# A change to a kernel

A Trainium2 kernel in raw Bass. Each change is traced through the code before it is run; then its result is given, and at the end why.

## The inputs

From the reference program:

~~~python
kernel_name = 'mk_seq_postln_d1_jaxref_r4_9f0d09'
~~~

The reference program's inputs, by name, type and shape:

~~~text
L0_attn_query: float32 [16, 512, 256]
L0_attn_wq: float32 [256, 256]
L0_attn_wk: float32 [256, 256]
L0_attn_wv: float32 [256, 256]
L0_attn_wo: float32 [256, 256]
L0_attn_Aq: float32 [256, 8]
L0_attn_Bq: float32 [8, 256]
L0_attn_Av: float32 [256, 8]
L0_attn_Bv: float32 [8, 256]
L0_ffn_W_exp: float32 [256, 1024]
L0_ffn_b_exp: float32 [1024]
L0_ffn_up_weights: float32 [10, 512, 2, 2]
L0_ffn_up_bias: float32 [1024]
L0_ffn_down_weights: float32 [10, 512, 2, 2]
L0_ffn_W_con: float32 [1024, 256]
L0_ffn_b_con: float32 [256]
L0_ffn_down_bias: float32 [256]
~~~

## The kernel

This version passes the check below. Parts that the changes do not touch are left out, as marked.

~~~python
import concourse.bass as bass
from concourse import mybir
from contextlib import ExitStack
FP32 = mybir.dt.float32
BF16 = mybir.dt.bfloat16
F32R = mybir.dt.float32r
ALU = mybir.AluOpType
ACT = mybir.ActivationFunctionType
AX = mybir.AxisListType
B, T, D = 16, 512, 256
H, DH = 16, 16
HID = 1024
P = 128
NT = T // P
KD = D // P
NHT = HID // P
GH = 4
NG = H // GH
UG = 5
NU = NG * UG
LEAD = 8
R = 8
HP = H // 2
GP = GH // 2
ROWS = P // 2
NK = 3 * DH
NM = 2
EPS = 1e-5
LORA = 4.0
SCALE = 0.25
STAGES_IN = 7
STAGES_X = 3
NPAIR = HID // 2
DMA = 16
SETUP_UNITS = (
# ... lines 36 to 41 left out
SCALED = {"XU": "XUA", "XD": "XDA"}
def finish():
    y, z = B - 2, B - 1
    def all_of(kind, b, *ns):
        return [(kind, b, n) for n in ns]
    def second(b, n):
        return [("W2B", b, n), ("W2E", b, n)]
# ... lines 49 to 64 left out
def steps(i, static):
    if static and i >= B:
        return finish() if i == B else []
    out = []
    def put(kind, b, n=0, top=B):
        if not static or 0 <= b < top:
            out.append((kind, b, n))
    def gemm(kind, b, n):
        put(kind, b, n)
        if kind == "W2":
            put("W2B", b, n)
            put("W2E", b, n)
        if kind in ("MT", "PV"):
            put({"MT": "MOUT", "PV": "OE"}[kind], b, n)
    def early(p):
        if p == 0:
            put("FILL", i, 3)
            if static and i == -1:
                gemm("QK", 0, 0)
            gemm("QK", i + 1, 1)
            for n in range(5, 8):
                gemm("W1", i - 2, n)
        elif p == 1:
            put("PV", i - 1, 3)
            gemm("MT", i, 1)
            put("OE", i - 1, 3)
            gemm("QK", i + 1, 2)
            put("HIGH", i + 1, 0)
            put("LOW", i + 1, 0)
            put("RAW", i - 1, 3)
            put("MROW", i, 1)
            put("QKH", i + 1, 0)
            put("BIAS", i - 2, 0)
        elif p == 2:
            gemm("QK", i + 1, 3)
            put("QKL", i + 1, 0)
            if not static or i >= 0:
                gemm("V", i + 1, 0)
            put("HI", i - 2, 1)
        elif p == 3:
            put("HIGH", i + 1, 1)
            put("LOW", i + 1, 1)
            if static and i == -1:
                gemm("V", 0, 0)
            gemm("V", i + 1, 1)
            put("LO", i - 2, 2)
            put("LO", i - 2, 3)
            put("RCP", i - 1, 1)
            put("REC", i - 1, 1)
            put("QKH", i + 1, 1)
            gemm("W2", i - 2, 0)
            gemm("W2", i - 2, 1)
            put("RB", i - 1, 1)
            put("BIAS", i - 2, 1)
            put("XRES", i - 1, 1)
        elif p == 4:
            put("QKL", i + 1, 1)
            gemm("PV", i, 0)
            gemm("MT", i, 2)
            put("ON", i - 1, 1)
            put("MROW", i, 2)
            put("FILL", i + 1, 0)
            put("RAW", i, 0)
        elif p == 5:
            gemm("WO", i - 1, 0)
            put("LNS", i - 1, 0)
            gemm("WO", i - 1, 1)
        elif p == 6:
            put("W2", i - 2, 2)
            put("W2B", i - 2, 2)
            gemm("MT", i, 3)
            put("W2E", i - 2, 2)
            gemm("W2", i - 2, 3)
            put("LNA", i - 1, 0)
            put("MROW", i, 3)
        elif p == 7:
            gemm("PV", i, 1)
            put("FILL", i + 1, 1)
            put("RAW", i, 1)
            gemm("XT", i - 1, 0)
            gemm("XT", i - 1, 1)
        elif p == 8:
            put("SMOC", i, 0)
            for n in range(4):
                gemm("W1", i - 1, n)
        else:
            gemm("W1", i - 1, 4)
            gemm("QK", i + 2, 0)
            gemm("MT", i + 1, 0)
            put("MROW", i + 1, 0)
            gemm("PV", i, 2)
            put("RCP", i, 0)
            put("REC", i, 0)
            put("RB", i, 0)
    def between(p):
        if p == 6:
            put("LNB", i - 1, 0)
            put("LNB", i - 1, 1)
    def late(p):
        if p == 0:
            put("ROPE", i + 1, 0)
            put("GE", i - 2, 1)
        elif p == 1:
            put("XRES", i - 1, 0)
            put("VC", i)
        elif p == 2:
            put("ROPE", i + 1, 1)
            put("SMOC", i - 1, 1)
        elif p == 4:
            put("LNS", i - 2, 2)
            put("XTL", i + 2, 0, B + 1)
        elif p == 5:
            put("LNS", i - 1, 1)
        elif p == 6:
            put("XHI", i + 2, 0, B + 1)
        elif p == 7:
            put("LNS", i - 2, 3)
            put("FILL", i + 1, 2)
        elif p == 8:
            if not static or i < B - 1:
                put("GE", i - 1, 0)
        elif p == 9:
            put("RAW", i, 2)
            put("LNB", i - 2, 2)
            put("LNB", i - 2, 3)
            put("OUT", i - 2)
            if not static or i < B - 1:
                put("HI", i - 1, 0)
    def last(p):
        if p == 0:
            put("LO", i - 2, 1)
        elif p == 2:
            put("ON", i - 1, 0)
        elif p == 7:
            put("XLO", i + 2, 0, B + 1)
        elif p == 8:
            put("LNA", i - 2, 1)
        elif p == 9:
            if not static or i < B - 1:
                put("LO", i - 1, 0)
    for p in range(NU // 2):
        early(p)
        for when, at, kind, first, count in SETUP_UNITS:
# ... lines 208 to 221 left out
        for when, at, kind, first, count in SETUP_UNITS:
# ... lines 223 to 226 left out
ST_BANK = [m % 4 for m in range(2 * NU)]
ST_BEFORE = [max(k - 2 * NU * (k >= m) for k in range(2 * NU) if ST_BANK[k] == ST_BANK[m])
             for m in range(2 * NU)]
PER = {"PV": NG, "QK": 4, "V": 2, "MT": NG, "WO": 2, "XT": KD, "W1": NHT, "W2": NT, "UM": NHT, "UT": 4, "DM": NHT}
RING = 4
def tiles(order):
    return [(kind, b, n, r) for kind, b, n in order if kind in PER or kind == "S" for r in range(1 + (kind == "S"))]
SHARED = [(kind, b - 5, n, r) for kind, b, n, r in tiles(steps(5, True))]
TURN = [(kind, n) for kind, _, n, _ in SHARED].index(("W1", 1)) + 1
BANK = {(kind, n, r): (k + (-len(SHARED) % RING) * (k >= TURN)) % RING for k, (kind, _, n, r) in enumerate(SHARED)}
EARLY = sum((tiles(steps(i, True)) for i in (-1, 0, 1)), [])
FIRST = {tile: (k - len(EARLY)) % RING for k, tile in enumerate(EARLY)}
HELD = {"W2B": "W2", "W2E": "W2", "OE": "PV"}
def bank(kind, b, n, r=0):
    kind = HELD.get(kind, kind)
    if isinstance(b, int) and (kind, b, n, r) in FIRST:
        return FIRST[kind, b, n, r]
    return BANK[kind, n, r]
def layer(nc, xT_d, x_d, wqk_d, wv_d, lora_d, wo_d, wexpT_d, upin_d, dnin_d, wx_d, bx_d, wcon_d,
          bout_d, cs_d, ident_d, mask_d, out_d):
    ctx = ExitStack()
    with ctx:
        def sb(name, shape, dt=FP32):
            return ctx.enter_context(nc.sbuf_tensor(name, shape, dt))
        def pb(name, shape, dt=FP32):
            return ctx.enter_context(nc.psum_tensor(name, shape, dt))
        def sem(name):
            return ctx.enter_context(nc.semaphore(name))
# ... lines 255 to 257 left out
        xT_hi = sb("xT_hi", [P, KD, T], F32R)
        xT_lo = sb("xT_lo", [P, KD, T], F32R)
# ... lines 260 to 272 left out
        with ExitStack() as before_g_hi0:
            setup = before_g_hi0.enter_context(nc.sbuf_tensor("setup", [P, P + 32], FP32))
        g_hi0 = sb("g_hi0", [P, NHT // 2, T], F32R)
        with ExitStack() as before_g_lo:
            gact = before_g_lo.enter_context(nc.sbuf_tensor("gact", [P, NHT, T], FP32))
# ... lines 278 to 280 left out
        wqk_hi = sb("wqk_hi", [P, KD, 4 * P], F32R)
        wqk_lo = sb("wqk_lo", [P, KD, 4 * P], F32R)
        wv_hi = sb("wv_hi", [P, KD, D], F32R)
        wv_lo = sb("wv_lo", [P, KD, D], F32R)
# ... lines 285 to 287 left out
        bias_out = sb("bias_out", [P, D])
        gbias = sb("gbias", [P, NHT])
        ident = sb("ident", [P, P])
        eye = sb("eye", [P, ROWS], BF16)
        maskb = sb("maskb", [P, 2, P], BF16)
# ... lines 293 to 301 left out
        with ExitStack() as before_w2:
            win_dn = before_w2.enter_context(nc.sbuf_tensor("win_dn", [P, 2, HID], FP32))
# ... lines 304 to 311 left out
        wqk = pT[:, 0, :].rearrange("p (k c) -> p k c", k=KD)
        wv = pT[:, 1, 0:KD * D].rearrange("p (k c) -> p k c", k=KD)
        lora = pT[0:R, 2, :].rearrange("p (a c) -> p a c", a=4)
        mask = pT[:, 3, 0:2 * P]
        b_out = pT[:, 3, T:2 * T].rearrange("p (a c) -> p a c", a=2)
# ... lines 317 to 326 left out
        qk_scr = nc.dram_tensor("qk_scr", (B, 2, 3, DH, H, T), FP32, kind="Internal").ap()
        o_scr = nc.dram_tensor("o_scr", (B, NG, P, T), FP32, kind="Internal").ap()
        m_scr = nc.dram_tensor("m_scr", (B, NG, NM, GH * NT, P), FP32, kind="Internal").ap()
        r_scr = nc.dram_tensor("r_scr", (B, 2, 8, T), FP32, kind="Internal").ap()
# ... lines 331 to 338 left out
        xh_done, xl_done, x1h_done = sem("xT_hi_done"), sem("xT_lo_done"), sem("x1T_hi_done")
# ... lines 340 to 355 left out
        c_in, wx_in, c_ready = sem("c_in"), sem("wx_in"), sem("c_ready")
        w_in = [sem("wqk_in"), sem("wv_in")]
        lo_in, cs_in, wz_in = sem("lora_in"), sem("cos_in"), sem("w_con_in")
        we_in = [sem(f"w_exp{k}_in") for k in range(2)]
        lora_mm, lora_add = sem("lora_mm"), sem("lora_add")
# ... lines 361 to 365 left out
        w_hi, w_lo = sem("w_hi"), sem("w_lo")
# ... lines 367 to 369 left out
        FILLN = 4 * DMA
        N_WX = 2
        block = ctx.enter_context(nc.Block())
        def each(eng, one):
            for i in (-1, 0, 1, 2):
                for s in steps(i, True):
                    one(s)
            with eng.Fori(3, B - 1) as i:
                for s in steps(i, False):
                    one(s)
            for i in (B - 1, B, B + 1):
                for s in steps(i, True):
                    one(s)
        def rotates_on(b):
            return nc.vector if isinstance(b, int) and b == 0 else nc.gpsimd
        def rotate(eng, b, n):
            eng.wait_ge(evac["QK"], 4 * b + 2 * n + 2)
            eng.tensor_tensor(rot[:, n, 0, :], rot[:, n, 0, :], rope_in[:, 0, :], ALU.subtract)
            eng.tensor_tensor(rot[:, n, 1, :], rot[:, n, 1, :], rope_in[:, 1, :], ALU.add)\
                .then_inc(rope_done, 1)
        def high_of(b, n):
            return x1T_hi if isinstance(b, int) and (b, n) == (0, 1) else rot_hi[:, :, :]
        def lows_on(b, j):
            return nc.vector if j > 1 or (isinstance(b, int) and b >= B - 2) else nc.gpsimd
        def low_parts(eng, b, j):
            half, part = j // 2, slice(2 * (j % 2), 2 * (j % 2) + 2)
            g = gact[:, 2 * j:2 * j + 2, :]
            eng.wait_ge(ghi_done, 4 * b + j + 1)
            eng.tensor_tensor(g_lo[:, 2 * j:2 * j + 2, :], g, g_hi[half][:, part, :].bitcast(FP32), ALU.subtract)\
               .then_inc(glo_done[half], 1)
        def rot_low(eng, b, n):
            eng.wait_ge(high_done, 2 * b + n + 1)
            eng.tensor_tensor(rot[:, n, :, :], rot[:, n, :, :], high_of(b, n).bitcast(FP32),
                              ALU.subtract).then_inc(low_done, 1)
        def x_low(eng, b):
            eng.wait_ge(xh_done, b + 1)
            eng.tensor_tensor(xT_lo[:, :, :], xT[:, :, :], xT_hi[:, :, :].bitcast(FP32),
                              ALU.subtract).then_inc(xl_done, 1)
        def wait(eng, s, value):
            if isinstance(value, int) and value <= 0:
                return
            eng.wait_ge(s, value)
        def hold(eng, s, value):
            if isinstance(value, int):
                wait(eng, s, value)
            else:
                eng.wait_ge(s, value)
                eng.sem_inc(passed[eng], 1)
        @block.sync
        def _(sp):
# ... lines 420 to 422 left out
            sp.dma_start(cs[:, :, :], cs_d).then_inc(cs_in, DMA)
            sp.dma_start(ident[:, :], ident_d).then_inc(c_in, DMA)
            sp.dma_start(mask, mask_d).then_inc(c_in, DMA)
            sp.dma_start(wo[:, :, :], wo_d.rearrange("(k p) c -> p k c", p=P)).then_inc(c_in, DMA)
            sp.dma_start(w_x[:, :, :, :, :], wx_d).then_inc(wx_in, DMA)
            sp.dma_start(b_x[:, :, :], bx_d).then_inc(wx_in, DMA)
            sp.dma_start(b_out, bout_d.partition_broadcast(P)).then_inc(c_in, DMA)
            def one(step):
                kind, b, n = step
# ... lines 432 to 478 left out
                elif kind == "MROW":
                    hold(sp, mrow_out, DMA * (NG * b + n + 1))
                    for r in range(2):
                        sp.dma_start(q_st[ROWS * r + NK:ROWS * r + NK + NM, GP * n:GP * n + GP, :].bitcast(FP32),
                                     m_scr[b, n, :, GP * NT * r:GP * NT * (r + 1), :]
                                     .rearrange("a (x t) q -> a x (t q)", x=GP)).then_inc(mrow_in, DMA)
# ... lines 485 to 499 left out
                elif kind == "RB":
                    hold(sp, rec_out, DMA * (2 * b + n + 1))
                    hold(sp, on_done, 2 * b)
                    if n == 0:
                        hold(sp, xl_done, min(b + 3, B + 1) if isinstance(b, int) else b + 3)
                    sp.dma_start(r_b[:, n, :],
                                 r_scr[b, n, :, :].unsqueeze(1).broadcast_to([8, DH, T]))\
# ... lines 507 to 509 left out
                    sp.dma_start(out_d[b, :, :].rearrange("(a p) c -> p a c", p=P), y[:, :, :])\
                      .then_inc(out_sent, DMA)
            each(sp, one)
            sp.wait_ge(out_sent, DMA * B)
        @block.tensor
        def _(pe):
            pe.wait_ge(lo_in, DMA)
            for n in range(2 * KD):
                w, k = n // KD, n % KD
                pe.matmul(ps_lora[n], lora[:, w, k * P:(k + 1) * P], lora[:, 2 + w, :],
                          start=True, stop=True).then_inc(lora_mm, 1)
            pe.wait_ge(lora_add, KD)
            pe.wait_ge(w_lo, 1)
            def mm3(out, w, x, low=None):
                n = len(w[0])
                for j, (a, c) in enumerate(((0, 0), (1, 0), (0, 1))):
                    if c and low:
                        pe.wait_ge(*low)
                    for k in range(n):
                        mm = pe.matmul(out, w[a][k], x[c][k], start=(j == 0 and k == 0),
                                       stop=(j == 2 and k == n - 1))
                return mm
            last = [None] * RING
            def evacuated(kind, b, n, r):
                if kind == "S":
                    wait(pe, max_done, 2 * (NU * b + n) + r + 1)
                elif kind == "W1":
                    wait(pe, evac_w1[n % 2], NHT // 2 * b + n // 2 + 1)
                else:
                    wait(pe, evac[kind], PER[kind] * b + n + 1)
            def one(step):
                kind, b, n = step
                pm = ps_m[:, bank(kind, b, n), :] if kind in PER or kind in HELD else None
                for r in range(2 if kind == "S" else int(kind in PER)):
                    k = bank(kind, b, n, r)
                    if last[k]:
                        evacuated(*last[k])
                    last[k] = (kind, b, n, r)
                if kind == "QK":
                    pe.wait_ge(xl_done, b + 1)
                    mm = mm3(pm,
                             [[w[:, k, n * P:(n + 1) * P] for k in range(KD)] for w in (wqk_hi, wqk_lo)],
                             [[x[:, k, :] for k in range(KD)] for x in (xT_hi, xT_lo)])
                    mm.then_inc(done["QK"], 1)
                elif kind == "V":
                    if isinstance(b, int) and b == 0:
                        pe.wait_ge(lora_add, 2 * KD)
                        pe.wait_ge(w_lo, 2)
                    for j in range(2):
                        ts = slice((2 * n + j) * P, (2 * n + j + 1) * P)
                        mm = mm3(pm[:, j * D:(j + 1) * D],
                                 [[x[:, k, ts] for k in range(KD)] for x in (xT_hi, xT_lo)],
                                 [[w[:, k, :] for k in range(KD)] for w in (wv_hi, wv_lo)])
                    mm.then_inc(done["V"], 1)
                elif kind == "S":
                    g, u = n // UG, n % UG
                    if u == 0:
                        pe.wait_ge(fill[g], FILLN * (b + 1))
                    scores = [ps_m[:, bank(kind, b, n, r), :] for r in range(2)]
                    def s_mm(r, off, x, qt, start):
                        rows, pr = slice(ROWS * r, ROWS * r + NK), GP * g + x
                        return pe.matmul(scores[r][:, off:off + (qt + 1) * P],
                                         q_st[rows, pr, qt * P:(qt + 1) * P],
                                         k_st[rows, pr, 0:(qt + 1) * P], start=start, stop=False,
                                         skip_group_check=True)
                    if u == GH:
                        for x in range(GP):
                            for r in range(2):
                                s_mm(r, 2 * P * x, x, 1, x == 0)
                    elif u % 2 == 0:
                        for r in range(2):
                            s_mm(r, 0, u // 2, 3, True)
                    else:
                        for r in range(2):
                            s_mm(r, 0, u // 2, 2, True)
                        for r in range(2):
                            s_mm(r, 3 * P, u // 2, 0, False)
                    for half in range(2):
                        for r in range(2):
                            rows = slice(ROWS * r, ROWS * (r + 1))
                            if u < GH and u % 2 == 0:
                                c = 3 * P + ROWS * half
                                o, e = scores[r][:, c:c + ROWS], eye[rows, :]
                            else:
                                blocks = scores[r].rearrange("p (x c) -> p x c", c=P)
                                blocks = blocks[:, 1:4:2, :] if u == GH else blocks[:, 2:4, :]
                                o = blocks[:, :, ROWS * half:ROWS * (half + 1)]
                                e = eye[rows, :].unsqueeze(1).broadcast_to([ROWS, 2, ROWS])
                            mm = pe.matmul(o, maskb[rows, half, :], e, start=False, stop=True,
                                           skip_group_check=True)
                            if half:
                                mm.then_inc(s_done, 1)
                elif kind == "ST":
# ... lines 603 to 606 left out
                    def t_mm(r, off, x, kt, start):
                        rows, pr = slice(ROWS * r, ROWS * r + NK + NM), GP * g + x
                        return pe.matmul(ps_t[:, ST_BANK[2 * n + r], off:off + (NT - kt) * P],
                                         k_st[rows, pr, kt * P:(kt + 1) * P],
                                         q_st[rows, pr, kt * P:T], start=start, stop=True,
                                         skip_group_check=True)
# ... lines 613 to 626 left out
                elif kind == "MT":
                    pe.wait_ge(max_done, 2 * (NU * b + UG * (n + 1)))
                    pe.transpose(pm[0:GH * NT, 0:P], m_raw[:, n % 2, :, :, :].rearrange("p r x t -> p (r x t)"),
                                 ident[:, :]).then_inc(done["MT"], 1)
                elif kind == "PV":
                    pe.wait_ge(vcopy, b + 1)
# ... lines 633 to 663 left out
                elif kind in ("W2", "W2B"):
# ... lines 665 to 674 left out
                    for k in ks:
                        mm = pe.matmul(pm[:, 0:D], g_lo[:, NHT // 2 * half + k, cols],
                                       w2_hi[:, NHT // 2 * half + k, :],
                                       start=False, stop=(half == 1 and k == NHT // 2 - 1))
                    if half:
                        mm.then_inc(done["W2"], 1)
# ... lines 681 to 690 left out
                elif kind == "UT":
# ... lines 692 to 694 left out
                    for t in range(4):
                        mm = pe.transpose(pm[:, t * P:(t + 1) * P],
                                          tile_up[4 * half + t][:, k * P:(k + 1) * P], ident[:, :])
                    mm.then_inc(done["UT"], 1)
                elif kind == "DM":
# ... lines 700 to 709 left out
                    last[BANK[kind, n, r]] = (kind, b + i - 1, n, r)
                for s in steps(i, False):
                    one(s)
            for kind, b, n, r in SHARED[-2 * RING:]:
                last[BANK[kind, n, r]] = (kind, b + B - 2, n, r)
            for i in (B - 1, B, B + 1):
                for s in steps(i, True):
                    one(s)
        @block.scalar
        def _(act):
            act.dma_start(wqk, wqk_d.rearrange("(k p) c -> p k c", p=P)).then_inc(w_in[0], DMA)
            act.dma_start(wv, wv_d.rearrange("(k p) c -> p k c", p=P)).then_inc(w_in[1], DMA)
            act.wait_ge(xT_in, DMA)
            act.activation(xT_hi[:, :, :], xT[:, :, :], ACT.Copy).then_inc(xh_done, 1)
            for half, cols in enumerate((slice(0, HID - NHT * 2), slice(HID - NHT * 2, 2 * HID - NHT * 2))):
                act.dma_start(win[0][half][:, 0:cols.stop - cols.start], upin_d[:, cols])\
                   .then_inc(win_in[0][half], DMA)
            act.wait_ge(lora_add, KD)
            act.activation(wqk_hi[:, :, :], wqk, ACT.Copy).then_inc(w_hi, 1)
            act.wait_ge(lora_add, 2 * KD)
            act.activation(wv_hi[:, :, :], wv, ACT.Copy).then_inc(w_hi, 1)
            def one(step):
                kind, b, n = step
                pm = ps_m[:, bank(kind, b, n), :] if kind in PER or kind in HELD else None
                if kind == "ST":
                    g, u = n // UG, n % UG
                    if u in (0, GH):
                        wait(act, done["PV"], NG * b + g - int(u == 0))
                    for r in range(2):
                        slot, half = (2 * GH, r) if u == GH else (GH * (g % 2) + 2 * (u // 2) + r, u % 2)
                        act.wait_ge(st_done, 2 * (NU * b + n) + r + 1)
                        act.activation(pT[:, slot, half * T:(half + 1) * T],
                                       ps_t[:, ST_BANK[2 * n + r], :],
                                       ACT.Exp, scale=SCALE).then_inc(exp_done, 1)
                elif kind == "OE" and n < NG - 1:
                    act.wait_ge(done["PV"], NG * b + n + 1)
                    wait(act, raw_out, DMA * (NG * b + n))
                    act.activation(o_raw[:, :], pm, ACT.Copy).then_inc(evac["PV"], 1)
                elif kind == "V":
                    act.wait_ge(done["V"], 2 * b + n + 1)
                    wait(act, vcopy, b)
                    act.activation(v_new[:, 2 * n:2 * n + 2, :].rearrange("p a c -> p (a c)"),
                                   pm, ACT.Copy).then_inc(evac["V"], 1)
                elif kind == "VC":
                    wait(act, done["PV"], NG * b)
                    act.wait_ge(evac["V"], 2 * b + 2)
                    act.wait_ge(pool_c, 1)
                    act.activation(v_aug[:, :, :, 0:DH],
                                   v_new[:, :, :].rearrange("p a (h d) -> p a h d", h=H), ACT.Copy)\
                       .then_inc(vcopy, 1)
                elif kind == "HIGH":
                    act.wait_ge(rope_done, 2 * b + n + 1)
                    if not (isinstance(b, int) and b == 0):
                        act.wait_ge(qkh_out, 2 * DMA * (2 * b + n))
                        act.wait_ge(low_done, 2 * b + n)
                    act.activation(high_of(b, n), rot[:, n, :, :], ACT.Copy).then_inc(high_done, 1)
                elif kind == "XT":
                    act.wait_ge(done["XT"], 2 * b + n + 1)
                    wait(act, done["W2"], NT * b)
                    act.activation(x1T_hi[:, n, :], pm, ACT.Copy).then_inc(x1h_done, 1)
                elif kind == "UT":
                    k, half = n // 2, n % 2
                    act.wait_ge(done["UT"], n + 1)
                    act.activation(w1_hi[:, k, T * half:T * (half + 1)], pm, ACT.Copy)\
                       .then_inc(w1h_done, 1)
                elif kind == "UM":
                    act.wait_ge(done["UM"], n + 1)
                    act.activation(b_x[:, 0, n:n + 1], pm[:, D:D + 1], ACT.Copy).then_inc(bb, 1)
                    act.activation(tile_up[n], pm[:, 0:D], ACT.Copy).then_inc(evac["UM"], 1)
                elif kind == "DM":
                    act.wait_ge(done["DM"], n + 1)
                    act.activation(w2_hi[:, n, :], pm[:, 0:D], ACT.Copy).then_inc(w2h_done, 1)
                elif kind in ("XUA", "XDA"):
                    k = int(kind == "XDA")
                    if not n and not k:
                        act.wait_ge(evac["UM"], NHT)
                    first, second, st, p = pair((tile_up, tile_dn)[k], k, n)
                    if n > 1:
                        act.wait_ge(bx[k], 2 * (n - 1))
                    elif k:
                        act.wait_ge(wz_in, DMA)
                        act.wait_ge(bx[0], 2 * (11 + n))
                    elif not n:
                        act.wait_ge(bf[1], STAGES_IN - 1)
                    for x, tile in enumerate((second, first)):
                        act.activation(tmp_x[:, n % 2, x, :], tile, ACT.Copy,
                                       scale=w_x[:, k, st, 1 + x, p:p + 1]).then_inc(bt[k], 1)
                elif kind == "XHI":
                    act.wait_ge(xT_in, DMA * (b + 1))
                    act.wait_ge(done["QK"], 4 * b)
                    act.wait_ge(done["V"], 2 * b)
                    act.activation(xT_hi[:, :, :], xT[:, :, :], ACT.Copy).then_inc(xh_done, 1)
                elif kind == "W1" and n % 2 == 0:
                    act.wait_ge(done["W1"], NHT * b + n + 1)
                    act.activation(gact[:, n, :], pm, ACT.Identity, bias=gbias[:, n:n + 1])\
# ... lines 805 to 810 left out
                elif kind == "HI":
                    act.wait_ge(gelu_done, 2 * b + n + 1)
                    wait(act, done["W2"], NT * b)
                    for j in range(2):
                        k = NHT // 2 * n + 2 * j
                        act.activation(g_hi[n][:, 2 * j:2 * j + 2, :], gact[:, k:k + 2, :], ACT.Copy)\
                           .then_inc(ghi_done, 1)
            each(act, one)
        @block.vector
        def _(dve):
            def lora_in(n):
                dve.wait_ge(w_in[n // KD], DMA)
                dst = (wqk, wv)[n // KD][:, n % KD, 0:D]
                dve.wait_ge(lora_mm, n + 1)
                dve.scalar_tensor_tensor(out=dst, in0=ps_lora[n], scalar=LORA, in1=dst,
                                         op0=ALU.mult, op1=ALU.add).then_inc(lora_add, 1)
            for n in range(KD):
                lora_in(n)
            dve.wait_ge(xh_done, 1)
            dve.tensor_tensor(xT_lo[:, :, :], xT[:, :, :], xT_hi[:, :, :].bitcast(FP32), ALU.subtract)\
               .then_inc(xl_done, 1)
            dve.wait_ge(w_hi, 1)
            dve.tensor_tensor(wqk_lo[:, :, :], wqk, wqk_hi[:, :, :].bitcast(FP32), ALU.subtract).then_inc(w_lo, 1)
            for n in range(KD, 2 * KD):
                lora_in(n)
            dve.wait_ge(w_hi, 2)
            dve.tensor_tensor(wv_lo[:, :, :], wv, wv_hi[:, :, :].bitcast(FP32), ALU.subtract).then_inc(w_lo, 1)
            dve.wait_ge(c_in, DMA * 4)
            dve.tensor_tensor(bias_out[:, :], b_out[:, 1, :], b_out[:, 0, :], ALU.add).then_inc(c_ready, 1)
            for r in range(2):
                rows = slice(ROWS * r, ROWS * (r + 1))
                ins = dve.tensor_copy(eye[rows, :], ident[rows, rows])
            ins.then_inc(c_ready, 1)
            dve.tensor_copy(maskb[:, :, :], mask.rearrange("p (h q) -> p h q", h=2)).then_inc(c_ready, 1)
            dve.wait_ge(cs_in, DMA)
            def one(step):
                kind, b, n = step
                pm = ps_m[:, bank(kind, b, n), :] if kind in PER or kind in HELD else None
                if kind == "S":
                    g, u = n // UG, n % UG
                    if u == 0:
                        wait(dve, done["MT"], NG * b + g - 1)
                    for r in range(2):
                        scores = ps_m[:, bank(kind, b, n, r), :]
                        dve.wait_ge(s_done, 2 * (NU * b + n) + r + 1)
                        if u == GH:
                            ins = dve.tensor_reduce(m_raw[:, g % 2, r, :, 1],
                                                    scores.rearrange("p (x c) -> p x c", x=GP),
                                                    AX.X, ALU.max, negate=True)
                        else:
                            for off, qt in ((0, 3),) if u % 2 == 0 else ((0, 2), (3 * P, 0)):
                                ins = dve.tensor_reduce(m_raw[:, g % 2, r, u // 2, qt:qt + 1],
                                                        scores[:, off:off + (qt + 1) * P],
                                                        AX.X, ALU.max, negate=True)
                        ins.then_inc(max_done, 1)
                elif kind == "QK":
                    dve.wait_ge(done["QK"], 4 * b + n + 1)
                    odd = n % 2
                    if odd:
                        wait(dve, rope_done, 2 * b + n // 2)
                        products = rope_in[:, :, :]
                    else:
                        if n == 0:
                            wait(dve, qkl_out, 2 * DMA * b)
                        products = rot[:, n // 2, :, :]
                    dve.tensor_tensor(products[:, 0, :], pm, cs[:, odd, :], ALU.mult)
                    dve.tensor_tensor(products[:, 1, :], pm, cs[:, 1 - odd, :], ALU.mult)\
                       .then_inc(evac["QK"], 1)
                elif kind == "ROPE" and rotates_on(b) == nc.vector:
                    rotate(dve, b, n)
                elif kind == "MT":
                    dve.wait_ge(done["MT"], NG * b + n + 1)
                    wait(dve, mrow_out, DMA * (NG * b + n))
                    turned = pm[0:GH * NT, 0:P]
                    dve.tensor_copy(m_row[:, 0, :].bitcast(F32R), turned).then_inc(mhi_done, 1)
                    dve.wait_ge(mhi_done, NG * b + n + 1)
                    dve.tensor_tensor(m_row[:, 1, :], turned, m_row[:, 0, :], ALU.subtract)\
                       .then_inc(evac["MT"], 1)
                elif kind == "XT":
                    dve.wait_ge(x1h_done, 2 * b + n + 1)
                    dve.tensor_tensor(x1T_lo[:, n, :], pm, x1T_hi[:, n, :].bitcast(FP32),
                                      ALU.subtract).then_inc(evac["XT"], 1)
                elif kind == "OE" and n == NG - 1:
                    dve.wait_ge(done["PV"], NG * b + n + 1)
                    wait(dve, raw_out, DMA * (NG * b + n))
# ... lines 896 to 900 left out
                elif kind == "WO":
                    dve.wait_ge(done["WO"], 2 * b + n + 1)
                    dve.wait_ge(xres_in[n], DMA * (b + 1))
                    rows = x_res[:, 2 * n:2 * n + 2, :].rearrange("p a c -> p (a c)")
                    dve.tensor_tensor(rows, pm, rows, ALU.add).then_inc(evac["WO"], 1)
                elif kind == "W1" and n % 2:
                    dve.wait_ge(done["W1"], NHT * b + n + 1)
                    dve.tensor_scalar(gact[:, n, :], pm, gbias[:, n:n + 1], None, ALU.add)\
                       .then_inc(evac_w1[1], 1)
                elif kind == "W2E":
                    dve.wait_ge(done["W2"], NT * b + n + 1)
                    dve.wait_ge(x1b_done, 2 * b + n // 2 + 1)
                    dve.tensor_tensor(y[:, n, :], pm[:, 0:D], y[:, n, :], ALU.add)\
                       .then_inc(evac["W2"], 1)
                elif kind == "LNS":
# ... lines 916 to 918 left out
                    for t in (2 * half, 2 * half + 1):
                        ins = dve.bn_stats(stats[:, ln, t, :], src[:, t, :])
                    ins.then_inc(st6[ln], 1)
                elif kind == "LNA":
                    hold(dve, st6[n], 2 * b + 2)
                    for t in range(NT):
                        ins = dve.bn_aggr(mv[:, n, t, :], stats[:, n, t, :])
                    ins.then_inc(mv2[n], 1)
                    dve.wait_ge(mv2[n], b + 1)
                    dve.tensor_scalar(ve[:, n, :], mv[:, n, :, 1], EPS, None, ALU.add)\
                       .then_inc(ve1[n], 1)
                elif kind == "LNB":
# ... lines 931 to 933 left out
                    for t in (2 * half, 2 * half + 1):
                        ins = dve.tensor_scalar(src[:, t, :], src[:, t, :], mv[:, ln, t, 0:1],
                                                rstd[:, ln, t:t + 1], ALU.subtract, ALU.mult)
                    ins.then_inc(lnd[ln], 1)
                elif kind == "BU":
                    butterfly_in(dve, 0, n + 1, mat[0], win[0], win_in[0], bf[0])
                elif kind == "UT":
# ... lines 941 to 943 left out
                    dve.tensor_tensor(w1_lo[:, k, cols], pm, w1_hi[:, k, cols].bitcast(FP32),
                                      ALU.subtract).then_inc(evac["UT"], 1)
                elif kind == "DM":
                    dve.wait_ge(w2h_done, n + 1)
                    dve.tensor_tensor(w2_lo[:, n, :], pm[:, 0:D], w2_hi[:, n, :].bitcast(FP32),
                                      ALU.subtract).then_inc(evac["DM"], 1)
                elif kind == "LO" and lows_on(b, n) == nc.vector:
                    low_parts(dve, b, n)
# ... lines 952 to 959 left out
                elif kind == "XB":
                    dve.wait_ge(bb, NHT)
                    c = NHT
                    for st in range(STAGES_X):
                        pairs = b_x[:, 0, :].rearrange("p (n x k) -> p n x k", x=2, k=2 ** st)
                        for half in range(2):
                            for x in range(2):
                                w = w_x[:, 0, st, 2 * half + x, :].rearrange("p (n k) -> p n k", k=2 ** st)
                                o = b_t[:, half, :] if x == 0 else b_u[:, half, :]
                                dve.tensor_tensor(o.rearrange("p (n k) -> p n k", k=2 ** st),
                                                  pairs[:, :, x, :], w, ALU.mult).then_inc(bb, 1)
                                c += 1
                        dve.wait_ge(bb, c)
                        for half in range(2):
                            dve.tensor_tensor(pairs[:, :, half, :],
                                              b_t[:, half, :].rearrange("p (n k) -> p n k", k=2 ** st),
                                              b_u[:, half, :].rearrange("p (n k) -> p n k", k=2 ** st),
                                              ALU.add).then_inc(bb, 1)
                            c += 1
                        dve.wait_ge(bb, c)
                    dve.tensor_tensor(gbias[:, :], b_x[:, 1, :], b_x[:, 0, :], ALU.add).then_inc(c_ready, 1)
                    dve.wait_ge(c_ready, 4)
            each(dve, one)
        @block.gpsimd
        def _(pool):
            pool.memset(mhalf[:, :], -0.5)
            pool.memset(k_st[:, :, :].bitcast(FP32), 1.0).then_inc(ones, 1)
            pool.memset(v_aug[:, :, :, :], 1.0).then_inc(pool_c, 1)
            for half, cols in enumerate((slice(0, HID - NHT * 2), slice(HID - NHT * 2, 2 * HID - NHT * 2))):
                pool.dma_start(win[1][half][:, 0:cols.stop - cols.start], dnin_d[:, cols])\
                    .then_inc(win_in[1][half], DMA)
            def one(step):
                kind, b, n = step
                if kind == "SEL":
                    g, u = n // UG, n % UG
                    hold(pool, exp_done, 2 * (NU * b + n + 1))
                    if u == GH:
                        v = pT[:, 2 * GH, :].rearrange("p (a c) -> p a c", a=GH)[:, :, 0:P]
                        pattern = [[0, GH], [1, P]]
                    elif u % 2 == 0:
                        v = pT[:, GH * (g % 2) + u:GH * (g % 2) + u + 2, 0:P]
                        pattern = [[0, 2], [1, P]]
                    else:
                        v = pT[:, GH * (g % 2) + u - 1:GH * (g % 2) + u + 1, T:T + 2 * P].rearrange("p x (a c) -> p x a c", a=2)
                        pattern = [[0, 2], [0, 2], [1, P]]
                    pool.affine_select(out=v, in_=v, compare_op=ALU.is_ge, fill=0.0, base=0, pattern=pattern,
                                       channel_multiplier=-1).then_inc(mask_done, 1)
                elif kind == "LOW":
                    rot_low(pool, b, n)
                elif kind == "LO" and lows_on(b, n) == nc.gpsimd:
                    low_parts(pool, b, n)
                elif kind == "XLO":
                    x_low(pool, b)
                elif kind == "ROPE" and rotates_on(b) == nc.gpsimd:
                    rotate(pool, b, n)
                elif kind == "ON":
                    pool.wait_ge(rb_in[n], DMA * (b + 1))
                    pool.wait_ge(oc_in[n], DMA * (b + 1))
                    pool.tensor_tensor(o_c[:, n, :], o_c[:, n, :], r_b[:, n, :], ALU.mult)\
                        .then_inc(on_done, 1)
                elif kind == "LNA":
                    pool.wait_ge(ve1[n], b + 1)
                    pool.tensor_tensor(rstd[:, n, :], ve[:, n, :], mhalf[:, :], ALU.pow)\
                        .then_inc(pw1[n], 1)
                elif kind == "BIAS":
                    pool.wait_ge(done["XT"], KD * (b + 1))
                    pool.wait_ge(c_ready, 3)
                    wait(pool, out_sent, DMA * b)
                    half = slice(2 * n, 2 * n + 2)
                    pool.tensor_tensor(y[:, half, :], x_res[:, half, :],
                                       bias_out[:, :].unsqueeze(1).broadcast_to([P, 2, D]), ALU.add)\
                        .then_inc(x1b_done, 1)
                elif kind == "BD":
                    butterfly_in(pool, 1, n + 1, mat[1], win[1], win_in[1], bf[1])
            each(pool, one)
def butterfly_in(eng, which, m, mat, w, w_in, count):
    size = NHT * 2 ** m
    def table(st):
        if st == STAGES_IN - 1:
            return w[1][:, 0:2 * NHT * 2 ** st]
        return w[0][:, NHT * (2 ** (st + 1) - 2):NHT * (2 ** (st + 2) - 2)]
    if m == 1:
        eng.wait_ge(w_in[0], DMA)
        paths = table(0)
    else:
        eng.wait_ge(count, m - 1)
        paths = mat[(m - 1) % 2][:, 0:size]
# ... lines 1047 to 1050 left out
        dst, wv = (x.rearrange("p (t o k) -> p t o k", t=NHT, o=2)
                   for x in (mat[m % 2][:, 0:2 * size], table(m)))
        src = paths.rearrange("p (t k) -> p t k", t=NHT).unsqueeze(2).broadcast_to([P, NHT, 2, k])
    else:
        dst, wv = (x.rearrange("p (k o) -> p k o", o=2) for x in (mat[m % 2][:, 0:2 * size], table(m)))
        src = paths.unsqueeze(2).broadcast_to([P, size, 2])
    eng.tensor_tensor(dst, src, wv, ALU.mult).then_inc(count, 1)
def pair(tiles, k, n):
    st, p = (n // 4, STAGES_X - 1 - n // 4)[k], n % 4
    size = 2 ** st
    a = (p // size) * 2 * size + p % size
    return tiles[a], tiles[a + size], st, p
def kernel(**inputs):
# ... lines 1064 to 1066 left out
    def inp(name):
        return np.asarray(inputs["L0_" + name])
# ... lines 1069 to 1074 left out
    wqk = np.concatenate([inp("attn_wq")[:, eo], inp("attn_wk")[:, eo]], axis=1)
    def stage_weights(w, turned):
        w = w.reshape(w.shape[0], NPAIR, 4).transpose(0, 2, 1)
        return w[:, [0, 2, 1, 3]] if turned else w
    up, down = stage_weights(inp("ffn_up_weights"), False), stage_weights(inp("ffn_down_weights"), True)
    def path_tables(raw, turned):
        out = []
        for st in (range(STAGES_IN) if not turned else reversed(range(STAGES_IN))):
            low, high = 2 ** st, 2 ** (STAGES_IN - 1 - st)
            w = raw[st].reshape(NHT, high, low, 2, 2)
            if turned:
                w = np.broadcast_to(w.transpose(3, 2, 0, 1, 4), (high, 2, low, NHT, high, 2))
            else:
                w = np.broadcast_to(w.transpose(1, 4, 0, 3, 2)[:, :, None], (high, 2, low, NHT, 2, low))
            out.append(w.reshape(P, -1))
        return np.concatenate(out, axis=1)
    def across(w):
        return w[STAGES_IN:].reshape(STAGES_X, 4, 4, P).transpose(3, 0, 1, 2)
# ... lines 1093 to 1117 left out
    for name in arrays:
        arrays[name] = np.ascontiguousarray(arrays[name])
        a = arrays[name]
        args.append(nc.dram_tensor(f"in_{name}", a.shape, mybir.dt.from_np(a.dtype), kind="ExternalInput").ap())
    args.append(nc.dram_tensor("out_0", (B, T, D), FP32, kind="ExternalOutput").ap())
# ... lines 1123 to 1126 left out
~~~

## The check

Each version is built for the chip and then run in the instruction-level simulator with its race detector on. The run must end, and the outputs must be finite and agree with the reference within bounds. A version can fail by a data race, a semaphore race, a deadlock, NaN or inf, wrong values, a read of memory that it has not written, or a refusal by the build. The simulator fills memory that was never written with NaN and refuses most reads of bytes that still belong to an earlier tile.

## Change 1, to the kernel above

~~~diff
--- before.py
+++ after.py
@@ -105,6 +105,7 @@
             put("HIGH", i + 1, 1)
             put("LOW", i + 1, 1)
             if static and i == -1:
+                put("WV", 0)
                 gemm("V", 0, 0)
             gemm("V", i + 1, 1)
             put("LO", i - 2, 2)
@@ -124,6 +125,8 @@
             put("ON", i - 1, 1)
             put("MROW", i, 2)
             put("FILL", i + 1, 0)
+            if static and i == -1:
+                put("FILL", 0, 1)
             put("RAW", i, 0)
         elif p == 5:
             gemm("WO", i - 1, 0)
@@ -139,7 +142,8 @@
             put("MROW", i, 3)
         elif p == 7:
             gemm("PV", i, 1)
-            put("FILL", i + 1, 1)
+            if not static or i >= 0:
+                put("FILL", i + 1, 1)
             put("RAW", i, 1)
             gemm("XT", i - 1, 0)
             gemm("XT", i - 1, 1)
@@ -150,7 +154,8 @@
         else:
             gemm("W1", i - 1, 4)
             gemm("QK", i + 2, 0)
-            gemm("MT", i + 1, 0)
+            if not static or i >= 0:
+                gemm("MT", i + 1, 0)
             put("MROW", i + 1, 0)
             gemm("PV", i, 2)
             put("RCP", i, 0)
@@ -160,6 +165,8 @@
         if p == 6:
             put("LNB", i - 1, 0)
             put("LNB", i - 1, 1)
+        elif p == 8 and static and i == -1:
+            gemm("MT", 0, 0)
     def late(p):
         if p == 0:
             put("ROPE", i + 1, 0)
@@ -519,10 +526,11 @@
                 pe.matmul(ps_lora[n], lora[:, w, k * P:(k + 1) * P], lora[:, 2 + w, :],
                           start=True, stop=True).then_inc(lora_mm, 1)
             pe.wait_ge(lora_add, KD)
-            pe.wait_ge(w_lo, 1)
-            def mm3(out, w, x, low=None):
+            def mm3(out, w, x, low=None, w_low=None):
                 n = len(w[0])
                 for j, (a, c) in enumerate(((0, 0), (1, 0), (0, 1))):
+                    if a and w_low:
+                        pe.wait_ge(*w_low)
                     if c and low:
                         pe.wait_ge(*low)
                     for k in range(n):
@@ -546,10 +554,14 @@
                         evacuated(*last[k])
                     last[k] = (kind, b, n, r)
                 if kind == "QK":
-                    pe.wait_ge(xl_done, b + 1)
+                    pe.wait_ge(xh_done, b + 1)
+                    start = isinstance(b, int) and (b, n) == (0, 0)
+                    if start:
+                        pe.wait_ge(w_hi, 1)
                     mm = mm3(pm,
                              [[w[:, k, n * P:(n + 1) * P] for k in range(KD)] for w in (wqk_hi, wqk_lo)],
-                             [[x[:, k, :] for k in range(KD)] for x in (xT_hi, xT_lo)])
+                             [[x[:, k, :] for k in range(KD)] for x in (xT_hi, xT_lo)],
+                             (xl_done, b + 1) if n == 0 else None, (w_lo, 1) if start else None)
                     mm.then_inc(done["QK"], 1)
                 elif kind == "V":
                     if isinstance(b, int) and b == 0:
@@ -563,6 +575,8 @@
                     mm.then_inc(done["V"], 1)
                 elif kind == "S":
                     g, u = n // UG, n % UG
+                    if isinstance(b, int) and (b, n) == (0, 0):
+                        pe.wait_ge(c_ready, 3)
                     if u == 0:
                         pe.wait_ge(fill[g], FILLN * (b + 1))
                     scores = [ps_m[:, bank(kind, b, n, r), :] for r in range(2)]
@@ -719,15 +733,13 @@
         def _(act):
             act.dma_start(wqk, wqk_d.rearrange("(k p) c -> p k c", p=P)).then_inc(w_in[0], DMA)
             act.dma_start(wv, wv_d.rearrange("(k p) c -> p k c", p=P)).then_inc(w_in[1], DMA)
+            act.wait_ge(lora_add, KD)
+            act.activation(wqk_hi[:, :, :], wqk, ACT.Copy).then_inc(w_hi, 1)
             act.wait_ge(xT_in, DMA)
             act.activation(xT_hi[:, :, :], xT[:, :, :], ACT.Copy).then_inc(xh_done, 1)
             for half, cols in enumerate((slice(0, HID - NHT * 2), slice(HID - NHT * 2, 2 * HID - NHT * 2))):
                 act.dma_start(win[0][half][:, 0:cols.stop - cols.start], upin_d[:, cols])\
                    .then_inc(win_in[0][half], DMA)
-            act.wait_ge(lora_add, KD)
-            act.activation(wqk_hi[:, :, :], wqk, ACT.Copy).then_inc(w_hi, 1)
-            act.wait_ge(lora_add, 2 * KD)
-            act.activation(wv_hi[:, :, :], wv, ACT.Copy).then_inc(w_hi, 1)
             def one(step):
                 kind, b, n = step
                 pm = ps_m[:, bank(kind, b, n), :] if kind in PER or kind in HELD else None
@@ -750,6 +762,9 @@
                     wait(act, vcopy, b)
                     act.activation(v_new[:, 2 * n:2 * n + 2, :].rearrange("p a c -> p (a c)"),
                                    pm, ACT.Copy).then_inc(evac["V"], 1)
+                elif kind == "WV":
+                    act.wait_ge(lora_add, 2 * KD)
+                    act.activation(wv_hi[:, :, :], wv, ACT.Copy).then_inc(w_hi, 1)
                 elif kind == "VC":
                     wait(act, done["PV"], NG * b)
                     act.wait_ge(evac["V"], 2 * b + 2)
@@ -826,22 +841,11 @@
                                          op0=ALU.mult, op1=ALU.add).then_inc(lora_add, 1)
             for n in range(KD):
                 lora_in(n)
+            dve.wait_ge(w_hi, 1)
+            dve.tensor_tensor(wqk_lo[:, :, :], wqk, wqk_hi[:, :, :].bitcast(FP32), ALU.subtract).then_inc(w_lo, 1)
             dve.wait_ge(xh_done, 1)
             dve.tensor_tensor(xT_lo[:, :, :], xT[:, :, :], xT_hi[:, :, :].bitcast(FP32), ALU.subtract)\
                .then_inc(xl_done, 1)
-            dve.wait_ge(w_hi, 1)
-            dve.tensor_tensor(wqk_lo[:, :, :], wqk, wqk_hi[:, :, :].bitcast(FP32), ALU.subtract).then_inc(w_lo, 1)
-            for n in range(KD, 2 * KD):
-                lora_in(n)
-            dve.wait_ge(w_hi, 2)
-            dve.tensor_tensor(wv_lo[:, :, :], wv, wv_hi[:, :, :].bitcast(FP32), ALU.subtract).then_inc(w_lo, 1)
-            dve.wait_ge(c_in, DMA * 4)
-            dve.tensor_tensor(bias_out[:, :], b_out[:, 1, :], b_out[:, 0, :], ALU.add).then_inc(c_ready, 1)
-            for r in range(2):
-                rows = slice(ROWS * r, ROWS * (r + 1))
-                ins = dve.tensor_copy(eye[rows, :], ident[rows, rows])
-            ins.then_inc(c_ready, 1)
-            dve.tensor_copy(maskb[:, :, :], mask.rearrange("p (h q) -> p h q", h=2)).then_inc(c_ready, 1)
             dve.wait_ge(cs_in, DMA)
             def one(step):
                 kind, b, n = step
@@ -878,6 +882,22 @@
                        .then_inc(evac["QK"], 1)
                 elif kind == "ROPE" and rotates_on(b) == nc.vector:
                     rotate(dve, b, n)
+                elif kind == "LOW" and rotates_on(b) == nc.vector:
+                    rot_low(dve, b, n)
+                elif kind == "WV":
+                    for k in range(KD, 2 * KD):
+                        lora_in(k)
+                    dve.wait_ge(w_hi, 2)
+                    dve.tensor_tensor(wv_lo[:, :, :], wv, wv_hi[:, :, :].bitcast(FP32), ALU.subtract)\
+                       .then_inc(w_lo, 1)
+                    dve.wait_ge(c_in, DMA * 4)
+                    dve.tensor_tensor(bias_out[:, :], b_out[:, 1, :], b_out[:, 0, :], ALU.add)\
+                       .then_inc(c_ready, 1)
+                    for r in range(2):
+                        rows = slice(ROWS * r, ROWS * (r + 1))
+                        ins = dve.tensor_copy(eye[rows, :], ident[rows, rows])
+                    ins.then_inc(c_ready, 1)
+                    dve.tensor_copy(maskb[:, :, :], mask.rearrange("p (h q) -> p h q", h=2)).then_inc(c_ready, 1)
                 elif kind == "MT":
                     dve.wait_ge(done["MT"], NG * b + n + 1)
                     wait(dve, mrow_out, DMA * (NG * b + n))
@@ -1004,7 +1024,7 @@
                         pattern = [[0, 2], [0, 2], [1, P]]
                     pool.affine_select(out=v, in_=v, compare_op=ALU.is_ge, fill=0.0, base=0, pattern=pattern,
                                        channel_multiplier=-1).then_inc(mask_done, 1)
-                elif kind == "LOW":
+                elif kind == "LOW" and rotates_on(b) == nc.gpsimd:
                     rot_low(pool, b, n)
                 elif kind == "LO" and lows_on(b, n) == nc.gpsimd:
                     low_parts(pool, b, n)
~~~

### Trace

1. The diff, in order.
 - `steps`: new `WV` before V(0,0) at i=-1, p=3. FILL(0,1) moves from p=7 to p=4. MT(0,0), with its MOUT, moves from p=9 to `between(8)`. All three only at i=-1.
 - PE: the opening wait on `w_lo` 1 goes. `mm3` gains `w_low`. QK waits on `xh_done`, with `w_hi`/`w_lo` at (0,0) and `xl_done` only at n=0. S(0,0) waits `c_ready` 3.
 - ACT: wqk_hi now precedes xT_hi, and wv_hi moves into `WV`.
 - DVE: wqk_lo now precedes xT_lo. lora_in(2), lora_in(3), wv_lo, bias_out, eye and maskb move into `WV`. LOW for b=0 is taken over.
 - Pool: LOW only where `rotates_on(b)` is gpsimd.

2. Prologue: can ACT, DVE and PE block each other? PE issues four lora matmuls after `lo_in`. DVE runs lora_in(0) and lora_in(1), so `lora_add`=2. ACT then writes wqk_hi (`w_hi`=1) and, after `xT_in`, xT_hi (`xh_done`=1). DVE passes `w_hi` 1 and writes wqk_lo (`w_lo`=1), then passes `xh_done` 1 and writes xT_lo (`xl_done`=1). Each wait looks only backwards, so the prologue ends.

3. QK(0,0): are all four operands waited for? j=0 reads wqk_hi and xT_hi, behind `w_hi` 1 and `xh_done` 1. j=1 has a=1, c=0 and reads wqk_lo behind `(w_lo, 1)`. j=2 has c=1 and reads xT_lo behind `(xl_done, 1)`. The tuple order matches `w[a]`, `x[c]`. Waits between matmuls of one accumulation group leave its flags alone: `start` only on the first, `stop` only on the last.

4. QK(b,n) with n>0 has no wait on `xl_done`. Does another cover it? QK(i+2,0) is put at p=9 of trip i and QK(i+1,1) at p=0 of the next, so the PE has passed `xl_done` b+1 at n=0 earlier in its own stream. For b=0, QK(0,0) precedes QK(0,1) at p=0 of i=-1. Middle trip i=5: QK(7,0) waits `xl_done` 8, and QK(7,1) in trip 6 follows. Last: QK(15,0) in trip 13 waits 16. XHI(b) waits `done["QK"]` 4*b before overwriting xT_hi, so `xh_done` cannot run ahead past its reader.

5. `WV` as a cross-engine step. DVE: lora_in(2) and lora_in(3) wait `w_in[1]` and `lora_mm` 3, 4, both from the prologue, giving `lora_add`=4. ACT waits 4, writes wv_hi, `w_hi`=2. DVE waits 2, writes wv_lo, `w_lo`=2. V(0,0) on PE waits `lora_add` 4 and `w_lo` 2, which implies wv_hi. The `put("WV", 0)` stands before `gemm("V", 0, 0)`, and p=2 skips V at i=-1, so no V comes earlier.

6. lora_in(2) and lora_in(3) now read `ps_lora` after QK(0,*) have been issued. Might a bank be overwritten? The declaration of ps_lora is left out. In the old order QK(0,0) needed only `w_lo` 1 and `xl_done` 1, both signalled ahead of lora_in(2) on DVE; nothing printed held QK(0,0) to QK(0,3), four ring tiles, until those reads. Sharing with the ring is therefore not suggested by the printed lines. If ps_lora shares with ps_t, the writer is ST; its `t_mm` reads rows up to `NK + NM`, the m rows that MROW fills from MT's DVE evacuation, later in DVE order than `WV`. ST's own wait is left out.

7. wv, mask and b_out live in pT slots 1 and 3 and are now read later. The printed writer of pT is the ST exponential, which needs ST's scores and so the MROW chain of step 6, behind `WV` on DVE. No printed overwrite comes sooner.

8. Moved constants: eye and maskb feed PE in S, ident feeds MT. Formerly DVE wrote eye and maskb before any QK evacuation. Now the first S, (0,0), waits `c_ready` 3: bias_out 1, eye 2, maskb 3, all from DVE. XB adds a fourth and then waits `c_ready` 4, so it must stand after `WV`; SETUP_UNITS is left out, though XB needs `bb` NHT, thus all UM evacuations. DVE waited `c_in` 4*16 before eye, so the same wait orders ident and wo for later PE work. BIAS on Pool keeps `c_ready` 3.

9. LOW(0,n) on DVE: a deadlock in DVE order? Order at i=-1: QK(0,0), QK(0,1), ROPE(0,0) at late p=0; QK(0,2), LOW(0,0) at p=1; QK(0,3), ROPE(0,1) at p=2; LOW(0,1), WV at p=3. LOW(0,0) waits `high_done` 1; ACT's HIGH(0,0) waits `rope_done` 1, already issued. LOW(0,1) waits 2, behind ROPE(0,1). The in-place subtraction reads rotate's output, and rope_done to HIGH to high_done orders that read by semaphore, as the Trainium skill's VectorE page demands for same-engine read-after-write.

10. `low_done` now has two incrementers. DVE gives 1 and 2. Pool's first, LOW(1,0), waits `high_done` 3, and HIGH(1,0) on ACT waits `low_done` 2. So Pool's third increment is ordered behind both of DVE's. No wait can be met by the wrong one. x1T_hi, read by LOW(0,1), is rewritten only at XT(0), behind PE work that depends on later DVE steps.

11. FILL(0,1) at p=4: its branch is left out. It stands after QKH(0,0), QKL(0,0), QKH(0,1) and QKL(0,1) in SP order and beside FILL(0,0). It goes to other pair slots than group 0 if it follows MROW's `GP * n` indexing. S(0,5) waits `fill[1]`, now signalled sooner.

12. MT(0,0) in `between(8)` waits `max_done` 10, so S(0,0) to S(0,4) must be before it. Is that met? The S placement is left out. LEAD=8 suggests unit 2p+8: p=6 gives 0, 1, p=7 gives 2, 3, p=8 gives 4, 5. With `between` falling between the two units, S(0,4) is issued and DVE's ten maxima complete; had it come before S(0,4), PE would hang. The name supports the first reading. Slots: EARLY is recomputed from `steps`, so FIRST follows the move, and `last[k]` still demands evacuation. DVE walks the same order: S(0,4), MT(0,0), S(0,5). SHARED, from trip 5, is unchanged, so the loop's banks hold.

13. Weighing: no printed line yields a certain fault. The riskiest new access is the PE reading eye/maskb in S(0,0), closed by `pe.wait_ge(c_ready, 3)`. Residual risk is the unseen position of `between(8)` and of the setup units, a hang if wrong. The forecast is a pass.

Verdict before the run: it passes the check (chance of passing: 81 in 100).

### Result

The version passed the check. It also gave the right result on a Trainium2 chip.

## Why change 1 passed

A near version failed with a data race:

~~~text
RaceCondition: Single-core race (core 0)
READ(eye) without proper synchronization with prior op WRITE(eye) which is DVE instruction #23, but this READ is only synchronized with DVE instructions through #21.
Prior Instruction I-5429 : DVE TensorCopy out=[dt.bfloat16@eye_set:[[64, 64], [1, 64]]] in=[dt.float32@ident_set:[[128, 64], [1, 64]]] 
Current Instruction I-932 :  PE Matmult out=[dt.float32@ps_m_set+1408:[[2048, 128], [1, 64]]] in=[dt.bfloat16@eye_set:[[64, 64], [1, 64]], dt.bfloat16@maskb_set:[[256, 64], [1, 128]]] start_tensor_calc=False stop_tensor_calc=True tile_size=(64, 128) tile_position=(0, 0) 
~~~

From that version to this one:

~~~diff
--- before.py
+++ after.py
@@ -576,4 +576,6 @@
                 elif kind == "S":
                     g, u = n // UG, n % UG
+                    if isinstance(b, int) and (b, n) == (0, 0):
+                        pe.wait_ge(c_ready, 3)
                     if u == 0:
                         pe.wait_ge(fill[g], FILLN * (b + 1))
~~~

The weakest place is the deferred constants. The change moves the writes of `eye` and `maskb` out of the DVE prologue into the DVE branch for `WV`, and it removes PE's opening `pe.wait_ge(w_lo, 1)`. PE reads both buffers in the mask matmuls of `S`: `pe.matmul(o, maskb[rows, half, :], e, start=False, stop=True, ...)`.

Before the change, those DVE writes preceded every DVE evacuation of QK, so PE's later waits on DVE-derived work covered them. Now they follow the QK evacuations and the rotations of batch 0. A wait that reaches only DVE instructions ahead of the copies no longer covers `eye`.

The near version lacks just the two added lines, and its message shows this: PE's Matmult read `eye` while synchronized with DVE only through #21, and the TensorCopy that wrote it is #23. In the `WV` branch the `wv_lo` subtraction stands two instructions before the first `eye` copy, so #21 is what PE's wait on `w_lo` 2 at V(0,0) reaches. The line `pe.wait_ge(c_ready, 3)` closes it. The three increments (`bias_out`, the second `eye` copy, `maskb`) come from DVE in that order, and the fourth, in `XB`, comes from DVE too.

The rule is stated in the Trainium skill's page "Trainium Architecture — The Big Picture": the engines run in parallel and synchronize only through semaphores. The first `eye` copy carries no increment; the message names a 64-row copy, and the passing run shows the detector accepts the later increment for it.

The trace in hindsight. The forecast was right. Step 8 decided it: it found the moved `eye` and `maskb` writes and counted `c_ready` to 3, which is the line the near version lacks.

Recounted: `lora_add` reaches 4, `w_lo` 2, `max_done` 10 for S(0,0) to S(0,4), and `low_done` gets 1 and 2 from DVE before Pool's first. Step 7 is wrong in one detail: it calls the ST exponential the printed writer of `pT`, but Pool's `SEL` (`pool.affine_select(out=v, in_=v, ...)`) and DVE's `lora_in` also write there. `SEL` runs only behind `exp_done`, and `lora_in` writes `wqk` and `wv` themselves, so its conclusion stands. 

Step 6 (the place of ps_lora, ST's wait), step 7 (other pT writers), step 11 (the FILL branch) and step 12 (`between(8)`, a guess from LEAD) rested on left-out lines. The pass settles them for the simulator: no hang and no race there. The chip run gave the right result.

To carry over. When constant writes move later in one engine's stream, check that each first reader on another engine waits on a semaphore incremented at or after those writes, since waits on that engine's earlier work no longer cover them.
